# Top-4 expert layers before and after linear attention with feature softmax

A Trainium2 kernel in Tile, and a series of changes to it. Each change is traced through the code, then its result is given.

The 4096 tokens form two groups of four 512-token blocks, and each group passes through an expert layer, an attention layer and a second expert layer. `route` normalises a block and picks four of 32 experts per token. `dispatch` packs the picks into blocks of five tokens, which an indirect DMA scatters to rows of the DRAM tile `xs`, previously zeroed by `cleared`. `experts` loads `xs` in quads of four 25-row tiles, multiplies each tile by its expert's columns of `w_sb` (into which `fold_experts` has folded scale and bias), and stores the results to `ys`; `combined` gathers them back and weights them. The generators on `waiting` are advanced by `step` inside the expert loops, and tracked accesses to each tile, DRAM tiles included, order the engines and DMAs.

## The inputs

The reference program's inputs, by name, type and shape:

~~~text
L0_attn_hidden_states: float32 [16, 256, 128]
L0_attn_Wq: float32 [128, 128]
L0_attn_bq: float32 [128]
L0_attn_Wk: float32 [128, 128]
L0_attn_bk: float32 [128]
L0_attn_Wv: float32 [128, 128]
L0_attn_bv: float32 [128]
L0_attn_Wfq: float32 [128, 128]
L0_attn_bfq: float32 [128]
L0_attn_Wfk: float32 [128, 128]
L0_attn_bfk: float32 [128]
L0_ffn_norm_scale: float32 [128]
L0_ffn_gate_w: float32 [32, 128]
L0_ffn_gate_b: float32 [32]
L0_ffn_w1: float32 [32, 256, 128]
L0_ffn_b1: float32 [32, 256]
L0_ffn_w2: float32 [32, 128, 128]
L0_ffn_b2: float32 [32, 128]
~~~

## The kernel

This version passes the check below.

~~~python
import math
from collections import deque
from contextlib import ExitStack
import concourse.bass as bass
import concourse.tile as tile
from concourse import mybir
from concourse.masks import make_identity
from concourse._compat import with_exitstack
F32 = mybir.dt.float32
BF16 = mybir.dt.bfloat16
U32 = mybir.dt.uint32
I32 = mybir.dt.int32
AF = mybir.ActivationFunctionType
ALU = mybir.AluOpType
AX = mybir.AxisListType
PE = mybir.EngineType.PE
DVE = mybir.EngineType.DVE
PSUM = bass.MemoryType.PSUM
DRAM = bass.MemoryType.DRAM
P = 128
NJ = 4
TB = NJ * P
SEQ = 2
GB = 4
GJ = GB * NJ
NE = 32
TOPK = 4
NH = 16
HD = 8
KVW = P + NH
EW = 3 * P
RB = 5
assert P * TOPK + NE * (RB - 1) == P * RB
BW = RB * P
BT = 25
RT = BT * RB
NT = (GJ * P + NE * (BT - 1)) // BT
NT = -(-NT // NJ) * NJ
NQ = NT // NJ
NTS = 24 * NJ
NB = NT * BT
LIMIT = 7.0
ALPHA = 1.702
EPS = 1e-5
SILU_LIMIT = ALPHA * LIMIT / (1.0 + math.exp(-ALPHA * LIMIT))
NONE = -1.0e38
ROUND = 8388608.0
@with_exitstack
def kernel_body(
    ctx: ExitStack,
    tc: tile.TileContext,
    x: bass.AP,
    wq: bass.AP,
    wk: bass.AP,
    wv: bass.AP,
    wfq: bass.AP,
    wfk: bass.AP,
    bq: bass.AP,
    bk: bass.AP,
    bv: bass.AP,
    bfq: bass.AP,
    bfk: bass.AP,
    norm_scale: bass.AP,
    gate_w: bass.AP,
    gate_b: bass.AP,
    w1: bass.AP,
    b1: bass.AP,
    w2: bass.AP,
    b2: bass.AP,
    out: bass.AP,
):
    nc = tc.nc
    n_tok = x.shape[0]
    n_blk = n_tok // TB
    n_grp = n_blk // GB
    x_blk = x.rearrange("(b i p s) h -> b p i (s h)", i=SEQ, p=P, s=2)
    out_blk = out.rearrange("(b i p s) h -> b p i (s h)", i=SEQ, p=P, s=2)
    const = ctx.enter_context(tc.tile_pool(name="const", bufs=1))
    wpool = ctx.enter_context(tc.tile_pool(name="weights", bufs=1))
    grp = ctx.enter_context(tc.tile_pool(name="grp", bufs=2))
    tmp = ctx.enter_context(tc.tile_pool(name="tmp", bufs=2))
    small = ctx.enter_context(tc.tile_pool(name="small", bufs=2))
    ep = ctx.enter_context(tc.tile_pool(name="ep", bufs=2))
    dram = ctx.enter_context(tc.tile_pool(name="dram", bufs=1, space=DRAM))
    ps_h = ctx.enter_context(tc.tile_pool(name="ps_h", bufs=2, space=PSUM))
    ps_t = ctx.enter_context(tc.tile_pool(name="ps_t", bufs=2, space=PSUM))
    ps_o = ctx.enter_context(tc.tile_pool(name="ps_o", bufs=1, space=PSUM))
    ps_bg = ctx.enter_context(tc.tile_pool(name="ps_bg", bufs=3, space=PSUM))
    x_tiles = {}
    def load_x(b):
        xt = tmp.tile([P, NJ, P], F32, tag="rows", name=f"x_{b}", bufs=6)
        nc.sync.dma_start(xt.rearrange("p (i s) h -> p i (s h)", i=SEQ), x_blk[b])
        x_tiles[b] = xt
    load_x(0)
    def column(ap, name):
        t = const.tile([P, 1], F32, tag=name, name=name)
        nc.sync.dma_start(t, ap.rearrange("(p o) -> p o", o=1))
        return t
    def spread(ap, name):
        t = const.tile([P, ap.shape[0]], F32, tag=name, name=name)
        nc.sync.dma_start(t, ap.partition_broadcast(P))
        return t
    def square(ap, name):
        t = wpool.tile([P, P], F32, tag=name, name=name)
        nc.sync.dma_start(t, ap)
        return t
    ns_c = column(norm_scale, "ns_c")
    gate_sb = wpool.tile([P, NE], F32, tag="gate_sb", name="gate_sb")
    nc.sync.dma_start(gate_sb, gate_w)
    gb_s = spread(gate_b, "gb_s")
    load_x(1)
    b1_sb = tmp.tile([P, NE, 2], F32, tag="b1_sb", name="b1_sb", bufs=1)
    nc.sync.dma_start(b1_sb, b1)
    for b in range(2, GB):
        load_x(b)
    b2_sb = wpool.tile([P, P], F32, tag="b2_sb", name="b2_sb")
    for t in range(NJ):
        nc.sync.dma_start(b2_sb[t * NE : (t + 1) * NE, :], b2)
    ident = const.tile([P, P], F32, tag="ident", name="ident")
    make_identity(nc, ident)
    iota_f = const.tile([P, P], F32, tag="iota_f", name="iota_f")
    iota_u = const.tile([P, P], U32, tag="iota_u", name="iota_u")
    nc.gpsimd.iota(iota_u, pattern=[[1, P]], base=0, channel_multiplier=0)
    nc.vector.tensor_copy(iota_f, iota_u)
    place = const.tile([P, RB], F32, tag="place", name="place")
    nc.vector.tensor_scalar(place, iota_f[:, 0:RB], 1.0, None, ALU.add)
    self_f = const.tile([P, 1], F32, tag="self_f", name="self_f")
    spare = const.tile([P, GJ], F32, tag="spare", name="spare")
    self_u = const.tile([P, 1], U32, tag="self_u", name="self_u")
    nc.gpsimd.iota(self_u, pattern=[[0, 1]], base=0, channel_multiplier=1)
    nc.vector.tensor_copy(self_f, self_u)
    nc.vector.tensor_scalar(spare, iota_f[:, 0:GJ], float(P), float(NB), ALU.mult, ALU.add)
    ones = const.tile([P, P], BF16, tag="ones", name="ones")
    nc.gpsimd.memset(ones, 1.0)
    def select(t, pattern, base, step):
        nc.gpsimd.affine_select(
            out=t, in_=t, compare_op=ALU.is_ge, fill=0.0,
            base=base, pattern=pattern, channel_multiplier=step,
        )
    upto_self = const.tile([P, 2, P], BF16, tag="upto_self", name="upto_self")
    nc.gpsimd.memset(upto_self, 1.0)
    select(upto_self[:, 0, :], [[1, P]], 0, -1)
    nc.vector.tensor_copy(upto_self[:, 1, :], ident)
    tri = const.tile([P, P], BF16, tag="tri", name="tri")
    same = const.tile([P, P], BF16, tag="same", name="same")
    late = const.tile([P, P], BF16, tag="late", name="late")
    first_exp = const.tile([P, 2, P], BF16, tag="first_exp", name="first_exp")
    nc.gpsimd.memset(tri, 1.0)
    nc.gpsimd.memset(same, 0.0)
    nc.gpsimd.memset(late, 0.0)
    nc.gpsimd.memset(first_exp, 1.0)
    tri_v = tri.rearrange("p (t e) -> p t e", t=NJ)
    select(tri_v, [[NE, NJ], [1, NE]], -1, -1)
    select(tri_v, [[-NE, NJ], [0, NE]], 0, 1)
    for t in range(NJ):
        for u in range(NJ):
            nc.gpsimd.affine_select(
                out=same[:, t * NE : (t + 1) * NE], in_=same[:, t * NE : (t + 1) * NE],
                compare_op=ALU.not_equal, fill=1.0,
                base=-u * NE, pattern=[[-1, NE]], channel_multiplier=1,
            )
            if u < t:
                nc.gpsimd.affine_select(
                    out=late[:, t * NE : (t + 1) * NE], in_=late[:, t * NE : (t + 1) * NE],
                    compare_op=ALU.not_equal, fill=1.0,
                    base=-u * NE, pattern=[[-1, NE]], channel_multiplier=1,
                )
    for c in range(2):
        v = first_exp[:, c, :].rearrange("p (t e) -> p t e", t=NJ)
        select(v, [[0, NJ], [1, NE]], c - 1, -1)
    own = const.tile([P, NJ], F32, tag="own", name="own")
    nc.gpsimd.memset(own, 1.0)
    select(own, [[-NE, NJ]], 0, 1)
    select(own, [[NE, NJ]], NE - 1, -1)
    minus = const.tile([P, NJ, P], BF16, tag="minus", name="minus")
    nc.vector.tensor_scalar(
        minus, own.unsqueeze(2).to_broadcast([P, NJ, P]), -float(RB), None, ALU.mult
    )
    mask = const.tile([P, KVW], F32, tag="mask", name="mask")
    nc.gpsimd.memset(mask, 1.0)
    for part, inner in ((mask[:, 0:P], HD), (mask[:, P:KVW], 1)):
        nc.gpsimd.affine_select(
            out=part, in_=part, compare_op=ALU.is_ge, fill=0.0,
            base=0, pattern=[[-HD, NH], [0, inner]], channel_multiplier=1,
        )
        nc.gpsimd.affine_select(
            out=part, in_=part, compare_op=ALU.is_ge, fill=0.0,
            base=HD - 1, pattern=[[HD, NH], [0, inner]], channel_multiplier=-1,
        )
    zero = tmp.tile([P, NJ * P], F32, tag="x1", name="zero")
    nc.gpsimd.memset(zero, 0.0)
    xs = [dram.tile([NB + GJ * P, BW], F32, tag=f"xs_{g}", name=f"xs_{g}") for g in range(n_grp)]
    ys = [dram.tile([NB, BW], F32, tag=f"ys_{g}", name=f"ys_{g}") for g in range(n_grp)]
    def cleared(g):
        words = NB * BW // P
        part = words // (NT // NJ)
        nc.sync.dma_start(
            xs[g][0:NB, :].rearrange("n w -> (n w)").rearrange(
                "(p c w) -> p c w", p=P, w=part
            ),
            zero[:, 0:part].unsqueeze(1).to_broadcast([P, words // part, part]),
        )
        rest = (NB - NTS * BT) * BW // P
        nc.sync.dma_start(
            ys[g][NTS * BT :, :].rearrange("n w -> (n w)").rearrange(
                "(p c w) -> p c w", p=P, w=rest // 4
            ),
            zero[:, 0 : rest // 4].unsqueeze(1).to_broadcast([P, 4, rest // 4]),
        )
    w_sb = wpool.tile([P, NE, EW], F32, tag="w_sb", name="w_sb")
    for c in range(NE // 8):
        s = slice(c * 8, (c + 1) * 8)
        nc.sync.dma_start(w_sb[:, s, 0 : 2 * P], w1[:, s].rearrange("h e t f -> h e (t f)"))
        nc.sync.dma_start(w_sb[:, s, 2 * P : EW], w2[:, s])
    w_flat = w_sb.rearrange("p e c -> p (e c)")
    cleared(0)
    def bank(name):
        return ps_bg.tile([P, TB], F32, tag="bg", name=name)
    for g in range(1, n_grp):
        cleared(g)
    wq_sb, wk_sb, wv_sb = square(wq, "wq_sb"), square(wk, "wk_sb"), square(wv, "wv_sb")
    wfq_sb, wfk_sb = square(wfq, "wfq_sb"), square(wfk, "wfk_sb")
    bq_c, bk_c = column(bq, "bq_c"), column(bk, "bk_c")
    bv_s, bfq_s, bfk_s = spread(bv, "bv_s"), spread(bfq, "bfq_s"), spread(bfk, "bfk_s")
    def transposed(src, name, pool=None, tag="bg"):
        width = src.shape[2]
        pt = (pool or ps_bg).tile([P, TB], F32, tag=tag, name=name)
        for j in range(NJ):
            nc.tensor.transpose(pt[:width, j * P : (j + 1) * P], src[:, j, :], ident)
        return pt
    less = const.tile([P, P], F32, tag="less", name="less")
    nc.vector.tensor_scalar(less, ns_c.to_broadcast([P, P]), -1.0 / P, None, ALU.mult)
    def folded(w, bias, chosen, name):
        width = bias.shape[1]
        pw = ps_h.tile([P, TB], F32, tag="ph", name=f"pw_{name}")[:, 0:width]
        nc.tensor.matmul(pw, less, w, start=True, stop=False)
        nc.tensor.matmul(pw, chosen, bias, start=False, stop=True)
        if len(w.shape) > 2:
            pw = pw.rearrange("p (e c) -> p e c", e=w.shape[1])
        nc.vector.scalar_tensor_tensor(w, w, ns_c, pw, ALU.mult, ALU.add)
    nc.vector.tensor_scalar(gb_s, gb_s, 1.0 / P, None, ALU.mult)
    folded(gate_sb, gb_s, ident, "gate")
    nc.vector.tensor_scalar(b1_sb[:, :, 1], b1_sb[:, :, 1], 1.0, None, ALU.add)
    pb1 = bank("pb1")
    nc.tensor.transpose(pb1[: 2 * NE, 0:P], b1_sb.rearrange("p e t -> p (e t)"), ident)
    b1_t = tmp.tile([2 * NE, P], F32, tag="wb", name="b1_t", bufs=1)
    nc.vector.tensor_scalar(b1_t, pb1[: 2 * NE, 0:P], 1.0 / P, None, ALU.mult)
    part = const.tile([2 * NE, 4], F32, tag="part", name="part")
    nc.vector.tensor_reduce(
        part, ident[: 2 * NE, 0 : 2 * NE].rearrange("p (c r) -> p r c", r=4), AX.X, ALU.add
    )
    pair = const.tile([2 * NE, NE // 2], F32, tag="pair", name="pair")
    nc.vector.tensor_reduce(
        pair, ident[: 2 * NE, 0 : 2 * NE].rearrange("p (c r) -> p c r", r=4), AX.X, ALU.add
    )
    b1_w = tmp.tile([2 * NE, 4, P], F32, tag="comb4", name="b1_w", bufs=1)
    nc.vector.tensor_tensor(
        b1_w, b1_t.unsqueeze(1).to_broadcast([2 * NE, 4, P]),
        part.unsqueeze(2).to_broadcast([2 * NE, 4, P]), ALU.mult,
    )
    pairs = tmp.tile([2 * NE, NE // 2, P], F32, tag="u", name="pairs", bufs=1)
    nc.vector.tensor_copy(pairs, pair.unsqueeze(2).to_broadcast([2 * NE, NE // 2, P]))
    def fold_experts():
        for c in range(NE // 2):
            folded(
                w_sb[:, 2 * c : 2 * c + 2, 0 : 2 * P], b1_w.rearrange("p r f -> p (r f)"),
                pairs[:, c, :], f"w{c}",
            )
        nc.vector.tensor_scalar(b2_sb, b2_sb, ALPHA, None, ALU.mult)
    def moments(src, name):
        stats = small.tile([P, NJ, nc.vector.BN_STATS_DIM], F32, tag="stats", name=f"st_{name}")
        mv = small.tile([P, NJ, nc.vector.BN_AGGR_DIM], F32, tag="mv", name=f"mv_{name}")
        for j in range(NJ):
            nc.vector.bn_stats(stats[:, j, :], src[:, j, :])
            nc.vector.bn_aggr(mv[:, j, :], stats[:, j, :])
        return mv
    class Block:
        pass
    class Group:
        def __init__(self, g, name):
            self.g, self.name = g, name
            self.blocks = []
            self.n = grp.tile([P, GB], BF16, tag="n", name=f"n_{name}", bufs=3)
            self.row = grp.tile([P, 2, GJ], U32, tag="row", name=f"row_{name}", bufs=3)
        def held(self, b, tag, shape, dtype, bufs):
            t = grp.tile(shape, dtype, tag=tag, name=f"{tag}_{self.name}{b}", bufs=bufs)
            setattr(self.blocks[b], tag, t)
        def enter(self, b):
            self.blocks.append(Block())
            self.held(b, "tn", [P, NJ, P], F32, GB + 1)
            self.held(b, "xr", [P, NJ, P], F32, 2 * GB + 2)
            self.held(b, "rank", [P, P], BF16, 2 * GB + 2)
            self.held(b, "combT", [P, P], F32, 2 * GB + 2)
            return self.blocks[b]
        def sort(self, b):
            self.held(b, "seg", [P, P], F32, 2 * GB + 2)
            self.held(b, "seg_b", [P, P], BF16, 2 * GB + 2)
            self.held(b, "off", [P, P], BF16, 2 * GB + 2)
            return self.blocks[b]
    def split(src, dtype, engine, tag, name):
        dst = tmp.tile([P, NJ, P], dtype, tag=tag, name=f"{tag}_{name}", bufs=1)
        engine.tensor_tensor(
            dst, src.unsqueeze(1).to_broadcast([P, NJ, P]),
            own.unsqueeze(2).to_broadcast([P, NJ, P]), ALU.mult,
        )
        return dst
    def route(st, src, b):
        name = f"{st.name}{b}"
        k = st.enter(b)
        mv = moments(src, name)
        mean, var = mv[:, :, 0], mv[:, :, 1]
        rr = small.tile([P, 2, NJ], F32, tag="rr", name=f"rr_{name}")
        sq = small.tile([P, 2, NJ], F32, tag="sq", name=f"sq_{name}")
        ra = small.tile([P, NJ], F32, tag="ra", name=f"ra_{name}")
        nc.vector.tensor_scalar(rr[:, 0, :], var, EPS, None, ALU.add)
        nc.vector.reciprocal(ra, rr[:, 0, :])
        nc.vector.tensor_tensor(ra, ra, var, ALU.mult)
        nc.vector.tensor_scalar(rr[:, 1, :], ra, EPS, None, ALU.add)
        nc.scalar.activation(sq, rr, AF.Sqrt)
        nc.vector.reciprocal(rr, sq)
        co = small.tile([P, 4, NJ], F32, tag="co", name=f"co_{name}")
        nc.vector.tensor_tensor(co[:, 0, :], rr[:, 0, :], rr[:, 1, :], ALU.mult)
        nc.vector.tensor_tensor(co[:, 1, :], co[:, 0, :], mean, ALU.mult)
        nc.vector.tensor_scalar(co[:, 1, :], co[:, 1, :], -1.0, 1.0, ALU.mult, ALU.add)
        nc.vector.tensor_scalar(co[:, 2, :], rr[:, 0, :], 0.5, 1.0, ALU.mult, ALU.add)
        nc.vector.scalar_tensor_tensor(
            co[:, 3, :], rr[:, 0, :], -0.5, mean, ALU.mult, ALU.mult
        )
        tn = k.tn
        for j in range(NJ):
            nc.vector.tensor_scalar(
                tn[:, j, :], src[:, j, :], co[:, 0, j : j + 1], co[:, 1, j : j + 1],
                ALU.mult, ALU.add,
            )
        yield
        pt = transposed(tn, f"pt_{name}")
        tT = tmp.tile([P, TB], F32, tag="cols", name=f"tT_{name}", bufs=4)
        nc.scalar.copy(tT, pt)
        for j in range(NJ):
            nc.vector.tensor_scalar(
                k.xr[:, j, :], src[:, j, :], co[:, 2, j : j + 1],
                co[:, 3, j : j + 1], ALU.mult, ALU.add,
            )
        yield
        pgate = bank(f"pgate_{name}").rearrange("p (j e) -> p j e", j=NJ)
        for j in range(NJ):
            nc.tensor.matmul(
                pgate[:, j, 0:NE], tT[:, j * P : (j + 1) * P], gate_sb, start=True, stop=True
            )
        g = small.tile([P, NJ, NE + TOPK], F32, tag="gates", name=f"gates_{name}")
        nc.gpsimd.memset(g[:, :, NE:], NONE)
        nc.scalar.copy(g[:, :, 0:NE], pgate[:, :, 0:NE])
        yield
        v8 = small.tile([P, NJ, 8], F32, tag="v8", name=f"v8_{name}")
        left = small.tile([P, NJ, NE + TOPK], F32, tag="left", name=f"left_{name}")
        for j in range(NJ):
            nc.vector.max(v8[:, j, :], g[:, j, 0:NE])
        nc.vector.memset(v8[:, :, TOPK:], NONE)
        for j in range(NJ):
            nc.vector.match_replace(left[:, j, :], v8[:, j, :], g[:, j, :], 2.0 * NONE)
        m = small.tile([P, NJ, NE], BF16, tag="m", name=f"m_{name}")
        nc.vector.tensor_tensor(m, left[:, :, 0:NE], g[:, :, 0:NE], ALU.not_equal)
        comb = small.tile([P, NJ, NE], F32, tag="comb", name=f"comb_{name}")
        nc.vector.tensor_tensor(
            comb, g[:, :, 0:NE], v8[:, :, 0:1].to_broadcast([P, NJ, NE]), ALU.subtract
        )
        nc.scalar.activation(comb, comb, AF.Exp)
        yield
        prank = bank(f"prank_{name}")
        nc.tensor.matmul(
            prank[:, 0 : 2 * P], m.rearrange("p j e -> p (j e)"),
            upto_self.rearrange("p c t -> p (c t)"), start=True, stop=True,
        )
        n = small.tile([P, 1], F32, tag="n32", name=f"n32_{name}")
        nc.vector.tensor_scalar(
            n, prank[:, P - 1 : P], 1.0 / RB, (RB - 1) / (2.0 * RB), ALU.mult, ALU.add
        )
        nc.vector.tensor_scalar(st.n[:, b : b + 1], n, ROUND, ROUND, ALU.add, ALU.subtract)
        mT = small.tile([P, P], BF16, tag="mT", name=f"mT_{name}")
        nc.scalar.copy(mT, prank[:, P : 2 * P])
        nc.vector.tensor_tensor(k.rank, prank[:, 0:P], mT, ALU.mult)
        nc.vector.tensor_tensor(comb, comb, m, ALU.mult)
        ws = small.tile([P, NJ], F32, tag="ws", name=f"ws_{name}")
        nc.vector.tensor_reduce(ws, comb, AX.X, ALU.add)
        nc.vector.reciprocal(ws, ws)
        nc.vector.tensor_scalar(ws, ws, 0.5 / ALPHA, None, ALU.mult)
        nc.vector.tensor_tensor(
            comb, comb, ws.unsqueeze(2).to_broadcast([P, NJ, NE]), ALU.mult
        )
        yield
        pc = bank(f"pc_{name}")
        nc.tensor.transpose(pc[:, 0:P], comb.rearrange("p j e -> p (j e)"), ident)
        nc.scalar.copy(k.combT, pc[:, 0:P])
        yield
    scattered = {}
    def dispatch(st):
        name, n = st.name, st.n
        nx = small.tile([P, GB + 1], BF16, tag="nx", name=f"nx_{name}")
        nc.vector.memset(nx[:, 0:1], 0.0)
        with nc.allow_low_precision("whole numbers up to 128"):
            for b in range(GB):
                nc.vector.tensor_tensor(
                    nx[:, b + 1 : b + 2], nx[:, b : b + 1], n[:, b : b + 1], ALU.add
                )
        pq = bank(f"pq_{name}")
        nc.tensor.matmul(pq[:, 0:GB], tri, n, start=True, stop=True)
        nc.tensor.matmul(pq[:, 8 : 8 + GB], same, nx[:, 0:GB], start=True, stop=False)
        nc.tensor.matmul(pq[:, 8 : 8 + GB], late, n, start=False, stop=True)
        nc.tensor.matmul(pq[:, 16:18], same, nx[:, GB - 1 : GB + 1], start=True, stop=True)
        lo = small.tile([P, GB], F32, tag="lo", name=f"lo_{name}")
        hi = small.tile([P, GB], F32, tag="hi", name=f"hi_{name}")
        at = small.tile([P, GB], F32, tag="at", name=f"at_{name}")
        nc.vector.tensor_copy(lo, pq[:, 0:GB])
        nc.vector.tensor_tensor(hi, lo, n, ALU.add)
        nc.vector.tensor_tensor(at, pq[:, 8 : 8 + GB], lo, ALU.subtract)
        nt = small.tile([P, 2], F32, tag="nt", name=f"nt_{name}")
        nc.vector.tensor_scalar(
            nt, pq[:, 16:18], 1.0 / BT, (BT - 1) / (2.0 * BT), ALU.mult, ALU.add
        )
        nt_b = small.tile([P, 2], BF16, tag="nt_b", name=f"nt_b_{name}")
        with nc.allow_low_precision("whole numbers up to 32"):
            nc.vector.tensor_scalar(nt_b, nt, ROUND, ROUND, ALU.add, ALU.subtract)
        pf = bank(f"pf_{name}")
        for c in range(2):
            nc.tensor.matmul(
                pf[:, 2 * c : 2 * c + 2], first_exp[:, c, :], nt_b, start=True, stop=True
            )
        f = small.tile([P, 4], F32, tag="f", name=f"f_{name}")
        nc.vector.tensor_copy(f, pf[:, 0:4])
        nc.vector.scalar_tensor_tensor(
            at, f[:, 1:2].to_broadcast([P, GB]), float(BT), at, ALU.mult, ALU.add
        )
        pick = small.tile([P, GB, 2 * NJ], F32, tag="pick", name=f"pick_{name}")
        nc.vector.tensor_copy(pick[:, :, NJ:], own.unsqueeze(1).to_broadcast([P, GB, NJ]))
        nc.vector.tensor_tensor(
            pick[:, :, 0:NJ], at.unsqueeze(2).to_broadcast([P, GB, NJ]),
            own.unsqueeze(1).to_broadcast([P, GB, NJ]), ALU.mult,
        )
        yield
        past = small.tile([NE, NT], BF16, tag="past", name=f"past_{name}")
        nc.vector.tensor_scalar(past, iota_f[:NE, 0:NT], f[:NE, 3:4], None, ALU.is_ge)
        pex = bank(f"pex_{name}")
        nc.tensor.matmul(pex[:, 0:NT], ones[:NE, :], past, start=True, stop=True)
        st.at_w = small.tile([P, NT], I32, tag="at_w", name=f"at_w_{name}")
        ex = small.tile([P, NT], F32, tag="ex", name=f"ex_{name}")
        nc.vector.tensor_scalar(ex, pex[:, 0:NT], float(NE - 1), None, ALU.min)
        nc.vector.tensor_scalar(st.at_w, ex, float(EW), None, ALU.mult)
        st.over = small.tile([P, 1], I32, tag="over", name=f"over_{name}")
        nc.vector.tensor_copy(st.over, pex[:, NTS : NTS + 1])
        yield
        sc = []
        for b in range(GB):
            js = slice(b * NJ, (b + 1) * NJ)
            k = st.sort(b)
            seg = k.seg
            nc.vector.tensor_scalar(seg, iota_f, lo[:, b : b + 1], None, ALU.is_ge)
            nc.vector.scalar_tensor_tensor(
                seg, iota_f, hi[:, b : b + 1], seg, ALU.is_lt, ALU.mult
            )
            nc.vector.scalar_tensor_tensor(
                k.off, iota_f, lo[:, b : b + 1], seg, ALU.subtract, ALU.mult
            )
            nc.scalar.copy(k.seg_b, seg)
            pi = bank(f"pi_{name}{b}")
            nc.tensor.matmul(pi[:, 0 : 2 * NJ], seg, pick[:, b, :], start=True, stop=True)
            num = small.tile([P, 2, NJ], F32, tag="num", name=f"num_{name}{b}")
            nc.vector.tensor_scalar(num[:, 0, :], pi[:, 0:NJ], self_f, None, ALU.add)
            nc.vector.scalar_tensor_tensor(
                num[:, 1, :], pi[:, NJ : 2 * NJ], 0.0, spare[:, js], ALU.is_equal, ALU.mult
            )
            nc.vector.tensor_tensor(num[:, 1, :], num[:, 1, :], num[:, 0, :], ALU.add)
            nc.vector.tensor_copy(st.row[:, :, js], num)
            yield
            rank4 = split(k.rank, BF16, nc.vector, "rank4", f"{name}{b}")
            pa = bank(f"pa_{name}{b}").rearrange("p (j c) -> p j c", j=NJ)
            for t in range(NJ):
                nc.tensor.matmul(
                    pa[:, t, :], rank4[:, t, :], k.seg_b, start=True, stop=False
                )
                nc.tensor.matmul(pa[:, t, :], minus[:, t, :], k.off, start=False, stop=True)
            for t in range(NJ):
                j = b * NJ + t
                o = tmp.tile([P, RB, P], F32, tag="o", name=f"o_{name}{j}")
                nc.vector.tensor_tensor(
                    o, pa[:, t, :].unsqueeze(1).to_broadcast([P, RB, P]),
                    place.unsqueeze(2).to_broadcast([P, RB, P]), ALU.is_equal,
                )
                s = tmp.tile([P, RB, P], F32, tag="s", name=f"s_{name}{j}", bufs=3)
                p0 = bank(f"p0_{name}{j}").rearrange("p (r h) -> p r h", h=P)
                p1 = bank(f"p1_{name}{j}")
                for r in range(RB):
                    nc.tensor.matmul(
                        p0[:, r, :] if r < 4 else p1[:, 0:P], o[:, r, :], k.tn[:, t, :],
                        start=True, stop=True,
                    )
                nc.scalar.copy(s[:, 0:4, :], p0)
                nc.vector.tensor_copy(s[:, 4, :], p1[:, 0:P])
                ins = nc.gpsimd.indirect_dma_start(
                    out=xs[st.g][:, :],
                    out_offset=bass.IndirectOffsetOnAxis(ap=st.row[:, 1, j : j + 1], axis=0),
                    in_=s.rearrange("p r h -> p (r h)"),
                    in_offset=None,
                )
                for other in sc:
                    tc.declare_no_dep(
                        ins.ins, other.ins, reason="blocks of a group are all different"
                    )
                sc.append(ins)
                yield
        scattered[name] = sc
    def loaded(tab, q, engine, top):
        _, vals = nc.values_load_multi_w_load_instructions(
            tab[0:1, q * NJ : (q + 1) * NJ], engines=[engine],
            min_val=0, max_val=top, skip_runtime_bounds_check_because="made on the chip from at most NE - 1",
        )
        return vals
    def experts(st, beside):
        name, g = st.name, st.g
        xs_q = xs[g][0:NB, :].rearrange("(q j n) (r h) -> q j (n r) h", j=NJ, n=BT, r=RB)
        ys_q = ys[g].rearrange("(q j n) (r h) -> q j (n r) h", j=NJ, n=BT, r=RB)
        xT, hw, off = {}, {}, {}
        def turned(src, name):
            pt = ps_t.tile([P, NJ, P], F32, tag="tp", name=f"p{name}")
            for t in range(NJ):
                nc.tensor.transpose(pt[:, t, 0:RT], src[:, t, :], ident[:RT, :RT])
            dst = ep.tile([P, NJ, RT], F32, tag=name[0:2], name=name)
            nc.scalar.copy(dst, pt[:, :, 0:RT])
            return dst
        def enter(q):
            xq = ep.tile([RT, NJ, P], F32, tag="xq", name=f"xq_{name}_{q}", bufs=2)
            nc.sync.dma_start(xq, xs_q[q].rearrange("j m h -> m j h"))
            xT[q] = turned(xq, f"xT_{name}_{q}")
        def first(q):
            off[q] = loaded(st.at_w, q, PE, (NE - 1) * EW)
            a = ep.tile([RT, NJ, P], F32, tag="a", name=f"a_{name}_{q}")
            lin = ep.tile([RT, NJ, P], F32, tag="lin", name=f"lin_{name}_{q}")
            x_q = xT.pop(q)
            for c in range(2):
                ph = ps_h.tile([P, 2, 2 * P], F32, tag="ph", name=f"ph_{name}_{q}_{c}")
                ts = slice(2 * c, 2 * c + 2)
                for s in range(2):
                    t = 2 * c + s
                    nc.tensor.matmul(
                        ph[:RT, s, :], x_q[:, t, :],
                        w_flat[:, bass.ds(off[q][t], 2 * P)], start=True, stop=True,
                    )
                nc.scalar.activation(a[:, ts, :], ph[:RT, :, 0:P], AF.Silu, scale=ALPHA)
                nc.vector.tensor_scalar(
                    lin[:, ts, :], ph[:RT, :, P : 2 * P], LIMIT + 1.0, 1.0 - LIMIT,
                    ALU.min, ALU.max,
                )
            nc.vector.scalar_tensor_tensor(a, a, SILU_LIMIT, lin, ALU.min, ALU.mult)
            hw[q] = a
        def second(q):
            hT = turned(hw.pop(q), f"hT_{name}_{q}")
            po = ps_o.tile([P, NJ, P], F32, tag="po", name=f"po_{name}_{q}")
            for t in range(NJ):
                nc.tensor.matmul(
                    po[:RT, t, :], hT[:, t, :],
                    w_flat[:, bass.ds(off[q][t] + 2 * P, P)], start=True, stop=True,
                )
            yq = ep.tile([RT, NJ, P], F32, tag="yq", name=f"yq_{name}_{q}", bufs=2)
            nc.scalar.copy(yq, po[:RT])
            nc.sync.dma_start(ys_q[q].rearrange("j m h -> m j h"), yq)
        def quads(lo, hi, beside):
            enter(lo)
            for q in range(lo, hi + 1):
                if q + 1 < hi:
                    enter(q + 1)
                if q < hi:
                    first(q)
                if q > lo:
                    second(q - 1)
                beside()
        quads(0, NTS // NJ, beside)
        yield
        more = nc.values_load(
            st.over[0:1, 0:1], min_val=0, max_val=NE,
            skip_runtime_bounds_check_because="made on the chip, a count of experts",
        )
        with tc.If(more < NE):
            quads(NTS // NJ, NQ, lambda: None)
    def combined(st, b, tag):
        name = f"{st.name}{b}"
        k = st.blocks[b]
        rank4 = split(k.rank, BF16, nc.vector, "rank4", f"c{name}")
        comb4 = split(k.combT, F32, nc.gpsimd, "comb4", name)
        got = []
        for t in range(NJ):
            j = b * NJ + t
            gt = tmp.tile([P, RB, P], F32, tag="gt", name=f"gt_{st.name}{j}", bufs=4)
            nc.gpsimd.indirect_dma_start(
                out=gt.rearrange("p r h -> p (r h)"),
                out_offset=None,
                in_=ys[st.g][:, :],
                in_offset=bass.IndirectOffsetOnAxis(ap=st.row[:, 0, j : j + 1], axis=0),
            )
            got.append(gt)
        def flat(a):
            return a.rearrange("p t c -> p (t c)")
        pa, pw = bank(f"pa_{name}"), bank(f"pwb_{name}")
        nc.tensor.matmul(pa, k.seg_b, flat(rank4), start=True, stop=False)
        nc.tensor.matmul(pa, k.off, flat(minus), start=False, stop=True)
        nc.tensor.matmul(pw, k.seg, flat(comb4), start=True, stop=True)
        wb = tmp.tile([P, NJ * P], F32, tag="wb", name=f"wb_{name}", bufs=1)
        nc.scalar.copy(wb, pw)
        yield
        u = tmp.tile([P, RB, NJ, P], F32, tag="u", name=f"u_{name}", bufs=1)
        for r in range(RB):
            nc.vector.scalar_tensor_tensor(
                flat(u[:, r]), pa, float(r + 1), wb, ALU.is_equal, ALU.mult
            )
        yield
        pu = bank(f"pu_{name}").rearrange("p (j h) -> p j h", j=NJ)
        for t in range(NJ):
            for r in range(RB):
                nc.tensor.matmul(
                    pu[:, t, :], u[:, r, t, :], got[t][:, r, :], start=(r == 0), stop=False
                )
            nc.tensor.matmul(pu[:, t, :], comb4[:, t, :], b2_sb, start=False, stop=True)
            yield
        r = tmp.tile([P, NJ, P], F32, tag=tag, name=f"{tag}_{name}")
        nc.vector.tensor_tensor(r, pu, k.xr, ALU.add)
        yield r
    def softmaxed(hT, w_a, b_a, w_b, b_b, name):
        py = bank(f"py_{name}")
        nc.tensor.matmul(py, w_a, hT, start=True, stop=True)
        yT = tmp.tile([P, TB], F32, tag="cols", name=f"yT_{name}", bufs=4)
        nc.scalar.activation(yT, py, AF.Identity, bias=b_a)
        yield
        pl = bank(f"plog_{name}").rearrange("p (j e) -> p j e", j=NJ)
        for j in range(NJ):
            nc.tensor.matmul(
                pl[:, j, :], yT[:, j * P : (j + 1) * P], w_b, start=True, stop=True
            )
        z = tmp.tile([P, NJ, P], F32, tag="rows", name=f"z_{name}", bufs=6)
        nc.vector.tensor_tensor(
            z, pl, b_b.unsqueeze(1).to_broadcast([P, NJ, P]), ALU.add
        )
        nm = small.tile([P, NJ], F32, tag="nm", name=f"nm_{name}")
        nc.vector.tensor_reduce(nm, z, AX.X, ALU.max, negate=True)
        yield
        zs = small.tile([P, NJ], F32, tag="zs", name=f"zs_{name}")
        for j in range(NJ):
            nc.scalar.activation(
                z[:, j, :], z[:, j, :], AF.Exp, bias=nm[:, j : j + 1],
                accum_out=zs[:, j : j + 1],
            )
        nc.vector.reciprocal(zs, zs)
        for j in range(NJ):
            nc.vector.tensor_scalar(
                z[:, j, :], z[:, j, :], zs[:, j : j + 1], None, ALU.mult
            )
        yield z
    def attention(x1, name):
        mv = moments(x1, f"a{name}")
        rs = small.tile([P, NJ], F32, tag="rs", name=f"rs_{name}")
        nc.vector.tensor_scalar(rs, mv[:, :, 1], EPS, None, ALU.add)
        nc.scalar.activation(rs, rs, AF.Sqrt)
        nc.vector.reciprocal(rs, rs)
        h = tmp.tile([P, NJ, P], F32, tag="rows", name=f"h_{name}", bufs=6)
        for j in range(NJ):
            nc.vector.tensor_scalar(
                h[:, j, :], x1[:, j, :], mv[:, j, 0:1], rs[:, j : j + 1],
                ALU.subtract, ALU.mult,
            )
        yield
        ph = transposed(h, f"ph_{name}")
        hT = tmp.tile([P, TB], F32, tag="cols", name=f"hT_{name}", bufs=4)
        nc.scalar.copy(hT, ph)
        yield
        for k in softmaxed(hT, wk_sb, bk_c, wfk_sb, bfk_s, f"k{name}"):
            yield
        pv = bank(f"pv_{name}").rearrange("p (j e) -> p j e", j=NJ)
        for j in range(NJ):
            nc.tensor.matmul(
                pv[:, j, :], hT[:, j * P : (j + 1) * P], wv_sb, start=True, stop=True
            )
        v = tmp.tile([P, NJ, KVW], F32, tag="v", name=f"v_{name}", bufs=1)
        nc.vector.memset(v[:, :, P:KVW], 1.0)
        nc.vector.tensor_tensor(
            v[:, :, 0:P], pv, bv_s.unsqueeze(1).to_broadcast([P, NJ, P]), ALU.add
        )
        yield
        pkv = bank(f"pkv_{name}")[:, 0 : SEQ * KVW].rearrange("p (i c) -> p i c", i=SEQ)
        for i in range(SEQ):
            for s in range(2):
                nc.tensor.matmul(
                    pkv[:, i, :], k[:, 2 * i + s, :], v[:, 2 * i + s, :],
                    start=(s == 0), stop=(s == 1),
                )
        kv = tmp.tile([P, SEQ, KVW], F32, tag="kv", name=f"kv_{name}")
        nc.vector.tensor_tensor(
            kv, pkv, mask.unsqueeze(1).to_broadcast([P, SEQ, KVW]), ALU.mult
        )
        yield
        for q in softmaxed(hT, wq_sb, bq_c, wfq_sb, bfq_s, f"q{name}"):
            yield
        pq = transposed(q, f"pq_{name}")
        qT = tmp.tile([P, TB], F32, tag="cols", name=f"qT_{name}", bufs=4)
        nc.scalar.copy(qT, pq)
        yield
        x2 = tmp.tile([P, NJ, P], F32, tag="rows", name=f"x2_{name}", bufs=6)
        for i in range(SEQ):
            pctx = bank(f"pctx_{name}_{i}")[:, 0 : 2 * KVW].rearrange("p (s c) -> p s c", s=2)
            for s in range(2):
                j = 2 * i + s
                nc.tensor.matmul(
                    pctx[:, s, :], qT[:, j * P : (j + 1) * P], kv[:, i, :],
                    start=True, stop=True,
                )
            rd = small.tile([P, 2, NH], F32, tag="rd", name=f"rd_{name}_{i}")
            nc.vector.reciprocal(rd, pctx[:, :, P:KVW])
            x2i = x2[:, 2 * i : 2 * i + 2, :]
            nc.vector.tensor_tensor(
                x2i.rearrange("p s (n d) -> p s n d", d=HD),
                pctx[:, :, 0:P].rearrange("p s (n d) -> p s n d", d=HD),
                rd.unsqueeze(3).to_broadcast([P, 2, NH, HD]),
                ALU.mult,
            )
            nc.vector.tensor_tensor(x2i, x2i, x1[:, 2 * i : 2 * i + 2, :], ALU.add)
            yield
        yield x2
    waiting = deque()
    def step(n=1):
        for _ in range(n):
            while waiting:
                try:
                    next(waiting[0])
                    break
                except StopIteration:
                    waiting.popleft()
    def finish():
        while waiting:
            step()
    first = [Group(g, f"f{g}") for g in range(n_grp)]
    last = {}
    def enter(g):
        for b in range(GB):
            blk = g * GB + b
            if g > 0:
                load_x(blk)
            yield from route(first[g], x_tiles.pop(blk), b)
        yield from dispatch(first[g])
    def middle(g):
        last[g] = Group(g, f"l{g}")
        for b in range(GB):
            for x1 in combined(first[g], b, "x1"):
                yield
            for x2 in attention(x1, f"{g}{b}"):
                yield
            yield from route(last[g], x2, b)
        yield from dispatch(last[g])
    def leave(g):
        for b in range(GB):
            for y in combined(last[g], b, "x1"):
                yield
            nc.sync.dma_start(
                out_blk[g * GB + b], y.rearrange("p (i s) h -> p i (s h)", i=SEQ)
            )
            yield
    waiting.append(enter(0))
    finish()
    fold_experts()
    beside = [enter(1), middle(0), middle(1), leave(0)]
    steps = [2, 5, 5, 2]
    for i in range(2 * n_grp):
        waiting.append(beside[i])
        e = experts(first[i] if i < n_grp else last[i - n_grp], lambda: step(steps[i]))
        next(e)
        finish()
        for _ in e:
            pass
    waiting.append(leave(1))
    finish()
_PRE = "L0_attn_"
_FFN = "L0_ffn_"
_OUT = (16, 256, 128)
def _laid_out(np, inputs):
    def get(name):
        return np.asarray(inputs[name])
    e, f2, h = get(_FFN + "w1").shape
    f = f2 // 2
    return {
        "x": get(_PRE + "hidden_states").reshape(-1, h),
        "wq": get(_PRE + "Wq").T,
        "wk": get(_PRE + "Wk").T,
        "wv": get(_PRE + "Wv").T,
        "wfq": get(_PRE + "Wfq").T,
        "wfk": get(_PRE + "Wfk").T,
        "bq": get(_PRE + "bq"),
        "bk": get(_PRE + "bk"),
        "bv": get(_PRE + "bv"),
        "bfq": get(_PRE + "bfq"),
        "bfk": get(_PRE + "bfk"),
        "norm_scale": get(_FFN + "norm_scale"),
        "gate_w": get(_FFN + "gate_w").T,
        "gate_b": get(_FFN + "gate_b"),
        "w1": get(_FFN + "w1").reshape(e, f, 2, h).transpose(3, 0, 2, 1),
        "b1": get(_FFN + "b1").reshape(e, f, 2).transpose(1, 0, 2),
        "w2": get(_FFN + "w2").transpose(2, 0, 1),
        "b2": get(_FFN + "b2"),
    }
def kernel(**inputs):
    import numpy as _np
    import concourse.bacc as _bacc
    import concourse.tile as _tile
    from concourse import mybir as _mybir
    from concourse.bass_utils import run_bass_kernel_spmd as _run
    nc = _bacc.Bacc("TRN2", target_bir_lowering=False, num_devices=1)
    arrays, args = {}, []
    for name, a in _laid_out(_np, inputs).items():
        a = _np.ascontiguousarray(a)
        arrays[f"in_{name}_dram"] = a
        args.append(
            nc.dram_tensor(
                f"in_{name}_dram", a.shape, _mybir.dt.from_np(a.dtype), kind="ExternalInput"
            ).ap()
        )
    n, s, h = _OUT
    args.append(
        nc.dram_tensor("out_0_dram", (n * s, h), _mybir.dt.float32, kind="ExternalOutput").ap()
    )
    with _tile.TileContext(nc) as tc:
        kernel_body(tc, *args)
    r = _run(nc, [arrays], core_ids=[0])
    return r.results[0]["out_0_dram"].reshape(_OUT)
~~~

## The check

Each version is built for the chip and then run in the instruction-level simulator with its race detector on. The run must end, and the outputs must be finite and agree with the reference within bounds. A version can fail by a data race (a PSUM bank conflict among them), a semaphore race, a deadlock, NaN or inf, wrong values, a read of memory that it has not written, or a refusal by the build. The simulator fills memory that was never written with NaN and refuses most reads of bytes that still belong to an earlier tile. Tile gives a tile its slot at its first write; tiles of one tag take their slots in the order in which the code first writes them, while other ready work may be reordered; a deadlock over slots is found when the kernel is built.

## Change 1, to the kernel above

~~~diff
--- before.py
+++ after.py
@@ -37,7 +37,6 @@
 NT = (GJ * P + NE * (BT - 1)) // BT
 NT = -(-NT // NJ) * NJ
 NQ = NT // NJ
-NTS = 24 * NJ
 NB = NT * BT
 LIMIT = 7.0
 ALPHA = 1.702
@@ -111,11 +110,11 @@
     load_x(1)
     b1_sb = tmp.tile([P, NE, 2], F32, tag="b1_sb", name="b1_sb", bufs=1)
     nc.sync.dma_start(b1_sb, b1)
-    for b in range(2, GB):
-        load_x(b)
     b2_sb = wpool.tile([P, P], F32, tag="b2_sb", name="b2_sb")
     for t in range(NJ):
         nc.sync.dma_start(b2_sb[t * NE : (t + 1) * NE, :], b2)
+    for b in range(2, GB):
+        load_x(b)
     ident = const.tile([P, P], F32, tag="ident", name="ident")
     make_identity(nc, ident)
     iota_f = const.tile([P, P], F32, tag="iota_f", name="iota_f")
@@ -200,20 +199,12 @@
             ),
             zero[:, 0:part].unsqueeze(1).to_broadcast([P, words // part, part]),
         )
-        rest = (NB - NTS * BT) * BW // P
-        nc.sync.dma_start(
-            ys[g][NTS * BT :, :].rearrange("n w -> (n w)").rearrange(
-                "(p c w) -> p c w", p=P, w=rest // 4
-            ),
-            zero[:, 0 : rest // 4].unsqueeze(1).to_broadcast([P, 4, rest // 4]),
-        )
     w_sb = wpool.tile([P, NE, EW], F32, tag="w_sb", name="w_sb")
     for c in range(NE // 8):
         s = slice(c * 8, (c + 1) * 8)
         nc.sync.dma_start(w_sb[:, s, 0 : 2 * P], w1[:, s].rearrange("h e t f -> h e (t f)"))
         nc.sync.dma_start(w_sb[:, s, 2 * P : EW], w2[:, s])
     w_flat = w_sb.rearrange("p e c -> p (e c)")
-    cleared(0)
     def bank(name):
         return ps_bg.tile([P, TB], F32, tag="bg", name=name)
     for g in range(1, n_grp):
@@ -230,42 +221,28 @@
         return pt
     less = const.tile([P, P], F32, tag="less", name="less")
     nc.vector.tensor_scalar(less, ns_c.to_broadcast([P, P]), -1.0 / P, None, ALU.mult)
-    def folded(w, bias, chosen, name):
+    def folded(w, bias, name):
         width = bias.shape[1]
-        pw = ps_h.tile([P, TB], F32, tag="ph", name=f"pw_{name}")[:, 0:width]
+        pw = bank(f"pw_{name}")[:, 0:width]
         nc.tensor.matmul(pw, less, w, start=True, stop=False)
-        nc.tensor.matmul(pw, chosen, bias, start=False, stop=True)
+        nc.tensor.matmul(pw, ident, bias, start=False, stop=True)
         if len(w.shape) > 2:
             pw = pw.rearrange("p (e c) -> p e c", e=w.shape[1])
         nc.vector.scalar_tensor_tensor(w, w, ns_c, pw, ALU.mult, ALU.add)
     nc.vector.tensor_scalar(gb_s, gb_s, 1.0 / P, None, ALU.mult)
-    folded(gate_sb, gb_s, ident, "gate")
+    folded(gate_sb, gb_s, "gate")
     nc.vector.tensor_scalar(b1_sb[:, :, 1], b1_sb[:, :, 1], 1.0, None, ALU.add)
     pb1 = bank("pb1")
     nc.tensor.transpose(pb1[: 2 * NE, 0:P], b1_sb.rearrange("p e t -> p (e t)"), ident)
     b1_t = tmp.tile([2 * NE, P], F32, tag="wb", name="b1_t", bufs=1)
     nc.vector.tensor_scalar(b1_t, pb1[: 2 * NE, 0:P], 1.0 / P, None, ALU.mult)
-    part = const.tile([2 * NE, 4], F32, tag="part", name="part")
-    nc.vector.tensor_reduce(
-        part, ident[: 2 * NE, 0 : 2 * NE].rearrange("p (c r) -> p r c", r=4), AX.X, ALU.add
-    )
-    pair = const.tile([2 * NE, NE // 2], F32, tag="pair", name="pair")
-    nc.vector.tensor_reduce(
-        pair, ident[: 2 * NE, 0 : 2 * NE].rearrange("p (c r) -> p c r", r=4), AX.X, ALU.add
-    )
-    b1_w = tmp.tile([2 * NE, 4, P], F32, tag="comb4", name="b1_w", bufs=1)
-    nc.vector.tensor_tensor(
-        b1_w, b1_t.unsqueeze(1).to_broadcast([2 * NE, 4, P]),
-        part.unsqueeze(2).to_broadcast([2 * NE, 4, P]), ALU.mult,
-    )
-    pairs = tmp.tile([2 * NE, NE // 2, P], F32, tag="u", name="pairs", bufs=1)
-    nc.vector.tensor_copy(pairs, pair.unsqueeze(2).to_broadcast([2 * NE, NE // 2, P]))
+    b1_d = dram.tile([NE // 2, 4 * P], F32, tag="b1_d", name="b1_d")
+    nc.sync.dma_start(b1_d.rearrange("c (r f) -> (c r) f", r=4), b1_t)
     def fold_experts():
         for c in range(NE // 2):
-            folded(
-                w_sb[:, 2 * c : 2 * c + 2, 0 : 2 * P], b1_w.rearrange("p r f -> p (r f)"),
-                pairs[:, c, :], f"w{c}",
-            )
+            bc = tmp.tile([P, 4 * P], F32, tag="cols", name=f"b1_{c}", bufs=4)
+            nc.sync.dma_start(bc, b1_d[c].partition_broadcast(P))
+            folded(w_sb[:, 2 * c : 2 * c + 2, 0 : 2 * P], bc, f"w{c}")
         nc.vector.tensor_scalar(b2_sb, b2_sb, ALPHA, None, ALU.mult)
     def moments(src, name):
         stats = small.tile([P, NJ, nc.vector.BN_STATS_DIM], F32, tag="stats", name=f"st_{name}")
@@ -445,8 +422,6 @@
         ex = small.tile([P, NT], F32, tag="ex", name=f"ex_{name}")
         nc.vector.tensor_scalar(ex, pex[:, 0:NT], float(NE - 1), None, ALU.min)
         nc.vector.tensor_scalar(st.at_w, ex, float(EW), None, ALU.mult)
-        st.over = small.tile([P, 1], I32, tag="over", name=f"over_{name}")
-        nc.vector.tensor_copy(st.over, pex[:, NTS : NTS + 1])
         yield
         sc = []
         for b in range(GB):
@@ -562,24 +537,15 @@
             yq = ep.tile([RT, NJ, P], F32, tag="yq", name=f"yq_{name}_{q}", bufs=2)
             nc.scalar.copy(yq, po[:RT])
             nc.sync.dma_start(ys_q[q].rearrange("j m h -> m j h"), yq)
-        def quads(lo, hi, beside):
-            enter(lo)
-            for q in range(lo, hi + 1):
-                if q + 1 < hi:
-                    enter(q + 1)
-                if q < hi:
-                    first(q)
-                if q > lo:
-                    second(q - 1)
-                beside()
-        quads(0, NTS // NJ, beside)
-        yield
-        more = nc.values_load(
-            st.over[0:1, 0:1], min_val=0, max_val=NE,
-            skip_runtime_bounds_check_because="made on the chip, a count of experts",
-        )
-        with tc.If(more < NE):
-            quads(NTS // NJ, NQ, lambda: None)
+        enter(0)
+        for q in range(NQ + 1):
+            if q + 1 < NQ:
+                enter(q + 1)
+            if q < NQ:
+                first(q)
+            if q > 0:
+                second(q - 1)
+            beside()
     def combined(st, b, tag):
         name = f"{st.name}{b}"
         k = st.blocks[b]
@@ -741,6 +707,8 @@
             if g > 0:
                 load_x(blk)
             yield from route(first[g], x_tiles.pop(blk), b)
+            if blk == 0:
+                fold_experts()
         yield from dispatch(first[g])
     def middle(g):
         last[g] = Group(g, f"l{g}")
@@ -761,16 +729,12 @@
             yield
     waiting.append(enter(0))
     finish()
-    fold_experts()
     beside = [enter(1), middle(0), middle(1), leave(0)]
     steps = [2, 5, 5, 2]
     for i in range(2 * n_grp):
         waiting.append(beside[i])
-        e = experts(first[i] if i < n_grp else last[i - n_grp], lambda: step(steps[i]))
-        next(e)
+        experts(first[i] if i < n_grp else last[i - n_grp], lambda: step(steps[i]))
         finish()
-        for _ in e:
-            pass
     waiting.append(leave(1))
     finish()
 _PRE = "L0_attn_"
~~~

The change runs all NQ quads in a plain `experts`, drops the `ys` zero-fill and the `cleared(0)` call, and folds expert biases through `b1_d` after the first block's `route`. Two things are to be checked: whether each `bc` load from `b1_d` follows the store of `b1_t` and gets a free `cols` slot, and whether every row of `xs_0` that `enter(q)` loads has been written.

`nc.sync.dma_start(b1_d.rearrange("c (r f) -> (c r) f", r=4), b1_t)` stores all 64 rows of `b1_t`, and every `bc` load reads the same DRAM tile `b1_d`. Both accesses are tracked on that tile, so each load waits for the store. `cols` has four slots, and a `bc` has one reader, the matmul of `ident` with `bias`, which needs no later `cols` tile. Slots come free in turn, and this place holds.

`xs[0]` has 2800 rows below `NB` and 2048 spare rows. The calls of `cleared` that remain are in `for g in range(1, n_grp):`, and 8 blocks in groups of 4 make `n_grp` 2, so only `xs[1]` is zeroed. Before `experts(first[0])` the only writer of `xs[0]` is the scatter in `dispatch`: 16 scatters of 128 rows, at most 2048 rows below `NB`.

The 28 calls of `enter(q)` load 100 rows each, all 2800. At least 752 of them, the padding behind experts' last blocks and the unused tiles, were never written. The `xq` loads therefore bring NaN from `xs_0`.

Verdict: it produces NaN or inf.

Result: the version produced NaN or inf.

~~~text
NonfiniteError: xs_0_223 has 14080 nan elements, 22%
~~~

## Change 2, to the kernel above

~~~diff
--- before.py
+++ after.py
@@ -766,11 +766,8 @@
     steps = [2, 5, 5, 2]
     for i in range(2 * n_grp):
         waiting.append(beside[i])
-        e = experts(first[i] if i < n_grp else last[i - n_grp], lambda: step(steps[i]))
-        next(e)
+        experts(first[i] if i < n_grp else last[i - n_grp], lambda: step(steps[i]))
         finish()
-        for _ in e:
-            pass
     waiting.append(leave(1))
     finish()
 _PRE = "L0_attn_"
~~~

The change replaces the `next(e)` call and the draining loop over `e` with a single bare call of `experts(...)`, leaving the body of `experts` as it was. Two things are to be checked: whether that call issues the quads that write `ys` before `combined` gathers from it, and whether the tail under `tc.If(more < NE)` still follows `finish()` for each group.

The body of `experts` still holds `yield` after `quads(0, NTS // NJ, beside)`, so `experts` is a generator function. The bare call `experts(first[i] if i < n_grp else last[i - n_grp], lambda: step(steps[i]))` builds a generator object, and no line advances it. None of the `enter`, `first` and `second` defined inside `experts` is called, so no `yq` is stored. The only writes to `ys[0]` are the zero-fill in `cleared`, from row `NTS * BT` = 2400 to 2799.

At i = 0 `finish()` runs `enter(1)`. At i = 1 it runs `middle(0)`, whose `combined(first[0], b, "x1")` gathers from `ys[0]` by `st.row[:, 0, j : j + 1]`. A group makes 2048 × 4 = 8192 picks at five to a block, so at least 1639 different rows are named, and only 400 rows hold anything. At least 1239 gathered rows are unwritten, and the `gt` tiles receive NaN.

The second place fails the same way: the `tc.If(more < NE)` tail lies behind that `yield` in the unadvanced generator, so it follows nothing and is never built.

Verdict: it produces NaN or inf.

Result: the version produced NaN or inf.

~~~text
NonfiniteError: ys_0_225 has 81920 nan elements, 100% of the runs that the gather moves
~~~

## Change 3, to the kernel above

~~~diff
--- before.py
+++ after.py
@@ -37,7 +37,6 @@
 NT = (GJ * P + NE * (BT - 1)) // BT
 NT = -(-NT // NJ) * NJ
 NQ = NT // NJ
-NTS = 24 * NJ
 NB = NT * BT
 LIMIT = 7.0
 ALPHA = 1.702
@@ -200,13 +199,6 @@
             ),
             zero[:, 0:part].unsqueeze(1).to_broadcast([P, words // part, part]),
         )
-        rest = (NB - NTS * BT) * BW // P
-        nc.sync.dma_start(
-            ys[g][NTS * BT :, :].rearrange("n w -> (n w)").rearrange(
-                "(p c w) -> p c w", p=P, w=rest // 4
-            ),
-            zero[:, 0 : rest // 4].unsqueeze(1).to_broadcast([P, 4, rest // 4]),
-        )
     w_sb = wpool.tile([P, NE, EW], F32, tag="w_sb", name="w_sb")
     for c in range(NE // 8):
         s = slice(c * 8, (c + 1) * 8)
@@ -445,8 +437,6 @@
         ex = small.tile([P, NT], F32, tag="ex", name=f"ex_{name}")
         nc.vector.tensor_scalar(ex, pex[:, 0:NT], float(NE - 1), None, ALU.min)
         nc.vector.tensor_scalar(st.at_w, ex, float(EW), None, ALU.mult)
-        st.over = small.tile([P, 1], I32, tag="over", name=f"over_{name}")
-        nc.vector.tensor_copy(st.over, pex[:, NTS : NTS + 1])
         yield
         sc = []
         for b in range(GB):
@@ -562,24 +552,15 @@
             yq = ep.tile([RT, NJ, P], F32, tag="yq", name=f"yq_{name}_{q}", bufs=2)
             nc.scalar.copy(yq, po[:RT])
             nc.sync.dma_start(ys_q[q].rearrange("j m h -> m j h"), yq)
-        def quads(lo, hi, beside):
-            enter(lo)
-            for q in range(lo, hi + 1):
-                if q + 1 < hi:
-                    enter(q + 1)
-                if q < hi:
-                    first(q)
-                if q > lo:
-                    second(q - 1)
-                beside()
-        quads(0, NTS // NJ, beside)
-        yield
-        more = nc.values_load(
-            st.over[0:1, 0:1], min_val=0, max_val=NE,
-            skip_runtime_bounds_check_because="made on the chip, a count of experts",
-        )
-        with tc.If(more < NE):
-            quads(NTS // NJ, NQ, lambda: None)
+        enter(0)
+        for q in range(NQ + 1):
+            if q + 1 < NQ:
+                enter(q + 1)
+            if q < NQ:
+                first(q)
+            if q > 0:
+                second(q - 1)
+            beside()
     def combined(st, b, tag):
         name = f"{st.name}{b}"
         k = st.blocks[b]
@@ -766,11 +747,8 @@
     steps = [2, 5, 5, 2]
     for i in range(2 * n_grp):
         waiting.append(beside[i])
-        e = experts(first[i] if i < n_grp else last[i - n_grp], lambda: step(steps[i]))
-        next(e)
+        experts(first[i] if i < n_grp else last[i - n_grp], lambda: step(steps[i]))
         finish()
-        for _ in e:
-            pass
     waiting.append(leave(1))
     finish()
 _PRE = "L0_attn_"
~~~

The change removes the split at NTS, the runtime `tc.If` and the zero-fill of the end of `ys`, so that `experts` becomes a plain function running all NQ quads. Two things are to be checked: whether every `ys` row that `combined` gathers is written by a `yq` store first, and whether `st.at_w` and `xs` hold valid contents for every quad up to NQ - 1.

`for q in range(NQ + 1)` with `NQ` = 28 calls `second(q - 1)` for quads 0 to 27. Each stores a `yq` of 125 × 4 × 128 words, which is 100 rows of 640, so 2800 rows, all of `NB`, are written. Experts fill at most (2048 + 32 × 24) / 25, hence 112 tiles, and an unused block's index is its own partition number, so every gathered row is below 2800. `experts` holds no `yield` now, so the bare call runs it whole. The stores for `first[0]` are issued at i = 0 and `middle(0)` starts at i = 1; `first[1]` runs at i = 1 before `middle(1)` at i = 2. `last[0]` and `last[1]` run at i = 2 and 3, before `leave(0)` and `leave(1)`. Tracking on `ys` makes each gather wait.

`st.at_w` has 112 columns, written by one instruction; quad 27 reads columns 108 to 111. The cap at 31 gives 31 × 384 = 11904, and 384 more columns end at 12288, the width of `w_flat`. `cleared` writes 128 × 28 × 500 words, exactly 2800 × 640, so unscattered `xs` rows hold zeros or earlier finite blocks.

Verdict: it passes the check.

Result: the version passed the check.

## Change 4, on top of change 3

~~~diff
--- before.py
+++ after.py
@@ -110,11 +110,11 @@
     load_x(1)
     b1_sb = tmp.tile([P, NE, 2], F32, tag="b1_sb", name="b1_sb", bufs=1)
     nc.sync.dma_start(b1_sb, b1)
-    for b in range(2, GB):
-        load_x(b)
     b2_sb = wpool.tile([P, P], F32, tag="b2_sb", name="b2_sb")
     for t in range(NJ):
         nc.sync.dma_start(b2_sb[t * NE : (t + 1) * NE, :], b2)
+    for b in range(2, GB):
+        load_x(b)
     ident = const.tile([P, P], F32, tag="ident", name="ident")
     make_identity(nc, ident)
     iota_f = const.tile([P, P], F32, tag="iota_f", name="iota_f")
@@ -199,13 +199,13 @@
             ),
             zero[:, 0:part].unsqueeze(1).to_broadcast([P, words // part, part]),
         )
+    cleared(0)
     w_sb = wpool.tile([P, NE, EW], F32, tag="w_sb", name="w_sb")
     for c in range(NE // 8):
         s = slice(c * 8, (c + 1) * 8)
         nc.sync.dma_start(w_sb[:, s, 0 : 2 * P], w1[:, s].rearrange("h e t f -> h e (t f)"))
         nc.sync.dma_start(w_sb[:, s, 2 * P : EW], w2[:, s])
     w_flat = w_sb.rearrange("p e c -> p (e c)")
-    cleared(0)
     def bank(name):
         return ps_bg.tile([P, TB], F32, tag="bg", name=name)
     for g in range(1, n_grp):
@@ -222,42 +222,28 @@
         return pt
     less = const.tile([P, P], F32, tag="less", name="less")
     nc.vector.tensor_scalar(less, ns_c.to_broadcast([P, P]), -1.0 / P, None, ALU.mult)
-    def folded(w, bias, chosen, name):
+    def folded(w, bias, name):
         width = bias.shape[1]
-        pw = ps_h.tile([P, TB], F32, tag="ph", name=f"pw_{name}")[:, 0:width]
+        pw = bank(f"pw_{name}")[:, 0:width]
         nc.tensor.matmul(pw, less, w, start=True, stop=False)
-        nc.tensor.matmul(pw, chosen, bias, start=False, stop=True)
+        nc.tensor.matmul(pw, ident, bias, start=False, stop=True)
         if len(w.shape) > 2:
             pw = pw.rearrange("p (e c) -> p e c", e=w.shape[1])
         nc.vector.scalar_tensor_tensor(w, w, ns_c, pw, ALU.mult, ALU.add)
     nc.vector.tensor_scalar(gb_s, gb_s, 1.0 / P, None, ALU.mult)
-    folded(gate_sb, gb_s, ident, "gate")
+    folded(gate_sb, gb_s, "gate")
     nc.vector.tensor_scalar(b1_sb[:, :, 1], b1_sb[:, :, 1], 1.0, None, ALU.add)
     pb1 = bank("pb1")
     nc.tensor.transpose(pb1[: 2 * NE, 0:P], b1_sb.rearrange("p e t -> p (e t)"), ident)
     b1_t = tmp.tile([2 * NE, P], F32, tag="wb", name="b1_t", bufs=1)
     nc.vector.tensor_scalar(b1_t, pb1[: 2 * NE, 0:P], 1.0 / P, None, ALU.mult)
-    part = const.tile([2 * NE, 4], F32, tag="part", name="part")
-    nc.vector.tensor_reduce(
-        part, ident[: 2 * NE, 0 : 2 * NE].rearrange("p (c r) -> p r c", r=4), AX.X, ALU.add
-    )
-    pair = const.tile([2 * NE, NE // 2], F32, tag="pair", name="pair")
-    nc.vector.tensor_reduce(
-        pair, ident[: 2 * NE, 0 : 2 * NE].rearrange("p (c r) -> p c r", r=4), AX.X, ALU.add
-    )
-    b1_w = tmp.tile([2 * NE, 4, P], F32, tag="comb4", name="b1_w", bufs=1)
-    nc.vector.tensor_tensor(
-        b1_w, b1_t.unsqueeze(1).to_broadcast([2 * NE, 4, P]),
-        part.unsqueeze(2).to_broadcast([2 * NE, 4, P]), ALU.mult,
-    )
-    pairs = tmp.tile([2 * NE, NE // 2, P], F32, tag="u", name="pairs", bufs=1)
-    nc.vector.tensor_copy(pairs, pair.unsqueeze(2).to_broadcast([2 * NE, NE // 2, P]))
+    b1_d = dram.tile([NE // 2, 4 * P], F32, tag="b1_d", name="b1_d")
+    nc.sync.dma_start(b1_d.rearrange("c (r f) -> (c r) f", r=4), b1_t)
     def fold_experts():
         for c in range(NE // 2):
-            folded(
-                w_sb[:, 2 * c : 2 * c + 2, 0 : 2 * P], b1_w.rearrange("p r f -> p (r f)"),
-                pairs[:, c, :], f"w{c}",
-            )
+            bc = tmp.tile([P, 4 * P], F32, tag="cols", name=f"b1_{c}", bufs=4)
+            nc.sync.dma_start(bc, b1_d[c].partition_broadcast(P))
+            folded(w_sb[:, 2 * c : 2 * c + 2, 0 : 2 * P], bc, f"w{c}")
         nc.vector.tensor_scalar(b2_sb, b2_sb, ALPHA, None, ALU.mult)
     def moments(src, name):
         stats = small.tile([P, NJ, nc.vector.BN_STATS_DIM], F32, tag="stats", name=f"st_{name}")
@@ -722,6 +708,8 @@
             if g > 0:
                 load_x(blk)
             yield from route(first[g], x_tiles.pop(blk), b)
+            if blk == 0:
+                fold_experts()
         yield from dispatch(first[g])
     def middle(g):
         last[g] = Group(g, f"l{g}")
@@ -742,7 +730,6 @@
             yield
     waiting.append(enter(0))
     finish()
-    fold_experts()
     beside = [enter(1), middle(0), middle(1), leave(0)]
     steps = [2, 5, 5, 2]
     for i in range(2 * n_grp):
~~~

The change moves some loads and `cleared(0)`, sends the expert biases through `b1_d` into broadcast `bc` tiles, and calls `fold_experts` after the first block's `route`. Two things are to be checked: whether the `bc` and `pw` tiles get `cols` and `bg` slots in code order without a circular wait, and whether row c of `b1_d`, once stored, matches the `w_sb` columns it is folded into.

`cols` has four slots, first written in the order `tT` of block 0, the sixteen `bc` tiles, then `tT` of block 1. When `fold_experts()` is reached, block 0's `route` has issued the gate matmuls that read its `tT`. Each `bc` is read by one matmul, and each `pw`, one 512-column bank of the three in `bg`, by one `scalar_tensor_tensor`. The `less` matmul before it needs `w_sb`, loaded earlier in the code, and none of these readers needs a later tile of either tag. Every slot comes free and no circle forms.

The transpose into `pb1` puts expert e, half t on partition 2e + t. The rearrange with r=4 places partitions 4c to 4c + 3 in row c of `b1_d`: expert 2c halves 0 and 1, then expert 2c + 1 halves 0 and 1. That is the column order of `w_sb[:, 2 * c : 2 * c + 2, 0 : 2 * P]`. The Trainium skill's page "DMA: Bandwidth & Descriptors" says a shared queue does not order two DMAs; the tracked write and read of `b1_d` make each load wait. `blk == 0` occurs once, before any `experts` call, and `cleared(0)` still precedes the scatters.

Verdict: it passes the check.

Result: the version passed the check.
